# A change to a kernel

A Trainium2 kernel in raw Bass. Each change is traced through the code before it is run; then its result is given, and at the end why.

## The inputs

From the reference program:

~~~python
kernel_name = 'mk_gps_d1_gnn_r32_2ffeb4'
~~~

The reference program's inputs, by name, type and shape:

~~~text
x: float32 [512, 1024]
src: int32 [8192]
dst: int32 [8192]
L0_gnn_W_hh: float32 [2048, 1024]
L0_gnn_b_hh: float32 [1024]
L0_gnn_W_oo: float32 [2048, 1024]
L0_gnn_b_oo: float32 [1024]
L0_gnn_W_ho: float32 [2048, 1024]
L0_gnn_b_ho: float32 [1024]
L0_gnn_W_a: float32 [1024, 1]
L0_gnn_b_a: float32 [1]
L0_gnn_W_hn: float32 [2048, 1024]
L0_gnn_b_hn: float32 [1024]
L0_gnn_W_on: float32 [2048, 1024]
L0_gnn_b_on: float32 [1024]
L0_mix_w_qkv: float32 [1024, 3072]
L0_mix_b_qkv: float32 [3072]
L0_mix_w_proj: float32 [1024, 1024]
L0_mix_b_proj: float32 [1024]
L0_ffn_ln1_g: float32 [1024]
L0_ffn_ln1_b: float32 [1024]
L0_ffn_w1: float32 [128, 1024]
L0_ffn_b1: float32 [128]
L0_ffn_ln2_g: float32 [128]
L0_ffn_ln2_b: float32 [128]
L0_ffn_w2: float32 [1024, 128]
L0_ffn_b2: float32 [1024]
~~~

## The kernel

This version passes the check below. Parts that the changes do not touch are left out, as marked.

~~~python
import numpy as np
import concourse.bass as bass
from concourse import mybir
F32 = mybir.dt.float32
F32R = mybir.dt.float32r
BF16 = mybir.dt.bfloat16
FP16 = mybir.dt.float16
I32 = mybir.dt.int32
U32 = mybir.dt.uint32
ALU = mybir.AluOpType
ACT = mybir.ActivationFunctionType
AX = mybir.AxisListType
RMAX = bass.bass_isa.ReduceOp.max
RADD = bass.bass_isa.ReduceOp.add
P = 128
N = 512
D = 1024
H = 128
HEADS = 16
HD = D // HEADS
MT = N // P
KT = D // P
CW = 512
HALF = KT * CW // 2
E = 8192
ET = E // P
E_HH, E_OO = 256, 1280
T_HO = (E - E_HH - E_OO) // P
T_OO = E_OO // P
T_RAW = T_HO + T_OO
NB = N // P
S_HO = T_HO + NB - 1
S_OO = T_OO + NB - 1
T_GATHERED = S_HO + S_OO
UT = T_GATHERED + E_HH // P
PLACE = 13
LN_EPS = 1e-5
ROUND = 12582912.0
NEG = -3.0e38
TABLES = 8
(HHT0, HHB0, HHT1, HHB1, K0, HN0, V0, HN1, K1, V1, Q0, Q1, ON0, ON1, PR0, PR1,
 BON0, BON1, BHN0, BHN1) = range(TABLES, TABLES + 20)
CHUNKS = TABLES + 20
BIASED = [c for c in range(TABLES) if c % 4 < 2] + [HHT0, HHT1, K0, HN0, V0, HN1, K1, V1, ON0, ON1, PR0, PR1]
STORED = list(range(TABLES)) + [HN0, HN1, ON0, ON1, PR0, PR1]
HH = (HHT0, HHB0, HHT1, HHB1)
ROWS = {c: list(range(MT)) for c in range(CHUNKS)}
ROWS.update({c: [0] for c in (HN0, HN1, BHN0, BHN1)})
ROWS.update({c: [1, 2, 3] for c in (ON0, ON1, BON0, BON1)})
ROWS.update({c: [0, 1] for c in HH})
FIRST = {}
_n = 0
for _c in range(CHUNKS):
    FIRST[_c] = _n
    _n += len(ROWS[_c])
RING = 3
TILES = {4: (0, 1), 5: (2, 3), 6: (2, 3), 7: (2, 3), HHT0: (1, 1), HHB0: (1, 1), HHT1: (1, 1), HHB1: (1, 1), K0: (3, 2), HN0: (0, 1),
         V0: (3, 2), HN1: (0, 1), K1: (3, 2), V1: (3, 2), Q0: (3, 2), Q1: (2, 2), ON0: (2, 2), ON1: (2, 2), PR0: (3, 2)}
assert sum(map(sum, TILES.values())) == T_GATHERED
MAXIMA = {PR1: (0, 36)}
T_EARLY = 36
SLOTS = 5
LAG = 3
LOADED = 4
POOL_ADDS = list(range(T_GATHERED))
HEAD = 4
ORDER = [1, 2, 3, 0]
POWERS = [(ORDER[j], r) for j, r in ((0, "r1"), (0, "r2"), (1, "r1"), (1, "r2"), (0, "r3"), (2, "r1"), (2, "r2"), (1, "r3"),
                                     (3, "r1"), (3, "r2"), (2, "r3"), (3, "r3"))]
USES = [("k", a, j) for a in range(2) for j in range(4)] + [("q", 0, j) for j in range(4)] + [("z", 0, j) for j in range(4)] + \
       [("q", 1, j) for j in range(4)] + [("z", 1, j) for j in range(4)]
ATTEND = {(Q1, 1, 0): [(0, 0), (0, 1)], (Q1, 1, 1): [(0, 2), (0, 3)], (ON0, 1, 0): [(1, 0), (1, 1)], (ON0, 1, 2): [(1, 2), (1, 3)]}
DEN8 = {(Q1, 0, 2): 0, (ON0, 0, 1): 1}
KV_AT = {(HN1, 0, 0): 0, (Q0, 0, 0): 1}
def build(nc, x, src, dst, wt, bias_rows, bq, w_a, b_a, ln1_g, ln1_b, w1, b1, ln2_g, ln2_b, w2, b2, out):
    xn_d = nc.dram_tensor("xn_scratch", (MT, P, D), F32, kind="Internal").ap()
    table_d = nc.dram_tensor("edge_tables", (2 * 2 * N, D), F32, kind="Internal").ap()
    table_tiles = table_d.rearrange("(b m p) d -> b m p d", m=MT, p=P)
    top_d = nc.dram_tensor("node_top", (MT, P, D), F32, kind="Internal").ap()
    mix_d = nc.dram_tensor("mix_out", (MT, P, D), F32, kind="Internal").ap()
    place = [16512]
    def region(nbytes):
        at = place[0]
        place[0] += (nbytes + 31) // 32 * 32
        assert place[0] <= 229344, place[0]
        return at
    def sb(name, shape, dt, at=None):
        size = int(np.prod(shape[1:])) * mybir.dt.size(dt)
        return nc.alloc_sbuf_tensor_at(name, shape, dt, offset=region(size) if at is None else at)
    xT_hi = sb("xT_hi", [P, KT, N], F32R)
    at_xT_lo = region(KT * N * 4)
# ... lines 92 to 97 left out
    w_lo = sb("w_lo", [P, RING, HALF], F32R)
    at_b = region(16384 + 64)
    w1_raw = sb("w1_raw", [P, D], F32, at_b)
    w2_raw = sb("w2_raw", [P, KT, H], F32, at_b + 4096)
    wq_tmp = sb("wq_tmp", [P, D], F32, at_b + 8192)
    feat_raw = sb("feat_raw", [P, 2, 2, D], F32, at_b)
    feat_dst_hi = sb("feat_dst_hi", [P, KT, E_HH], F32R, at_b)
    feat_dst_lo = sb("feat_dst_lo", [P, KT, E_HH], F32R, at_b + 8192)
    kbuf = sb("kbuf", [P, MT, CW], F32, at_b)
    vbuf = sb("vbuf", [P, MT, 4, P + 1], F32, at_b + 8192)
    qT1 = sb("qT1", [P, 4, N], F32, at_b)
    xn_raw = sb("xn_raw", [P, MT, D], F32, at_b)
    top = sb("top", [P, MT, D], F32, at_b)
    q8 = [sb(f"q8_{m}", [P, D], BF16, at_b + 4096 * m) for m in range(MT)]
    q8T = [sb(f"q8T_{m}", [P, KT, P], BF16, at_b + 4096 * m + 2048) for m in range(MT)]
    at_edge = region(4096 + 2048)
    wa_bc = sb("wa_bc", [P, D], F32, at_edge)
    other = sb("other_node", [P, 2, N], BF16, at_edge + 4096)
    hot_src = sb("hot_src", [P, 2, N], FP16, at_edge)
    hot_hi = sb("hot_hi", [P, 2, N], FP16, at_edge + 2048)
    hot_lo = sb("hot_lo", [P, 2, N], FP16, at_edge + 4096)
    at_stage = region(4096)
    stage = sb("stage", [P, 2, CW], F32, at_stage)
    y1 = [sb(f"y1_{m}", [P, H], F32, at_stage + 1024 * m) for m in range(MT)]
    y2 = [sb(f"y2_{m}", [P, H], F32, at_stage + 1024 * m + 512) for m in range(MT)]
    at_big = region(32768 + 16384)
    x_in = sb("x_in", [P, MT, D], F32, at_big)
    xn = sb("xn", [P, MT, D], F32, at_big + 16384)
    rows = sb("gathered_rows", [P, SLOTS, 2, D], F32, at_big)
    last_hi = sb("last_w_hi", [P, HALF], F32R, at_big + 32768)
    last_lo = sb("last_w_lo", [P, HALF], F32R, at_big + 40960)
    hot_place = sb("hot_place", [P, T_RAW, P], FP16, at_big)
    ho_values = sb("ho_values", [P, T_HO, 2, S_HO], FP16, at_big + 16384)
    oo_values = sb("oo_values", [P, T_OO, 2, S_OO], FP16, at_big + 16384 + 11456)
    xn_hi = [sb(f"xn_hi{k}", [P, MT, P], F32R, at_big + 4096 * k) for k in range(KT)]
    xn_lo = [sb(f"xn_lo{k}", [P, MT, P], F32R, at_big + 4096 * k + 2048) for k in range(KT)]
    x2 = sb("x2", [P, MT, D], F32, at_big)
    hbuf = sb("hbuf", [P, MT, D], F32, at_big + 16384)
    at_q = region(8192)
    feat_src_hi = sb("feat_src_hi", [P, KT, E_HH], F32R, at_q)
    qT0 = sb("qT0", [P, 4, N], F32, at_q)
    above = sb("above", [P, 3, ET], F32, at_q)
    in_block = sb("in_block", [P, NB, T_RAW], F32, at_q + 768)
    counted = sb("counted", [P, NB, T_RAW], F32, at_q + 1760)
    placed = sb("placed", [P, NB, T_RAW], F32, at_q + 2752)
    position = sb("position", [P, T_RAW], F32, at_q + 3744)
    tile_no = sb("tile_no", [P, T_RAW], F32, at_q + 4000)
    place_no = sb("place_no", [P, T_RAW], F32, at_q + 4256)
    dst_1 = sb("dst_1", [P, T_RAW], F32, at_q + 4512)
    seg_ends = sb("seg_ends", [P, 2 * NB + 1], F32, at_q + 4768)
    seg_offset = sb("seg_offset", [P, 2 * NB], F32, at_q + 4832)
    seg_tiles = sb("seg_tiles", [P, 2 * NB], F32, at_q + 4864)
    first_tile = sb("first_tile", [P, NB, 2], F32, at_q + 4896)
    seg_rows = sb("seg_rows", [P, 2 * NB], FP16, at_q + 4928)
    same_tile = sb("same_tile", [P, PLACE, S_HO], FP16, at_q + 4960)
    dst_sorted = sb("dst_sorted", [P, T_GATHERED], F32, at_q + 6400)
    block_f = sb("block_f", [P, T_GATHERED], F32, at_q + 6688)
    src_raw = sb("src_raw", [P, ET], F32, at_q + 6976)
    dst_raw = sb("dst_raw", [P, ET], F32, at_q + 7232)
    AT_hi = sb("AT_hi", [P, MT, N], F32R, at_q)
    g1_bc = sb("g1_bc", [P, D], F32, at_q)
    bb1_bc = sb("bb1_bc", [P, D], F32, at_q + 4096)
    oT_hi = [sb(f"oT_hi{k}", [P, N], F32R, (at_b + 8192, at_big + SLOTS * 8192)[k // 4] + 2048 * (k % 4))
             for k in range(KT)]
    oT_lo = [sb(f"oT_lo{k}", [P, N], F32R, (at_q, at_b)[k // 4] + 2048 * (k % 4)) for k in range(KT)]
    at_kv = region(8192)
    feat_src_lo = sb("feat_src_lo", [P, KT, E_HH], F32R, at_kv)
    tmp = sb("tmp", [P, 2, N], F32, at_kv)
    before16 = sb("before16", [P, P], FP16, at_kv)
    ones16 = sb("ones16", [P, P], FP16, at_kv + 256)
    x_part = sb("x_part", [P, MT, CW], F32, at_kv)
    kvb = sb("kvb", [P, KT, P], F32, at_kv + 4096)
    AT_lo = sb("AT_lo", [P, MT, N], F32R, at_kv)
    b2_bc = sb("b2_bc", [P, D], F32, at_kv)
    b1_bc = sb("b1_bc", [P, H], F32, at_kv + 4096)
    g2_bc = sb("g2_bc", [P, H], F32, at_kv + 4608)
    bb2_bc = sb("bb2_bc", [P, H], F32, at_kv + 5120)
    at_braw = region(2048)
    b_raw = sb("b_raw", [P, CW], F32, at_braw)
    q2 = [sb(f"q2_{m}", [P, H], BF16, at_braw + 512 * m) for m in range(MT)]
    q2T = [sb(f"q2T_{m}", [P, P], BF16, at_braw + 512 * m + 256) for m in range(MT)]
# ... lines 179 to 201 left out
    src_row = sb("src_row", [P, T_GATHERED], I32)
    dst_row = sb("dst_row", [P, T_GATHERED], I32)
# ... lines 204 to 226 left out
    bank_low = nc.alloc_psum_tensor("bank_low", [P, NB, CW], F32)
    bank_high = nc.alloc_psum_tensor("bank_high", [P, NB, CW], F32)
    bank = [t[:, i, :] for t in (bank_low, bank_high) for i in range(NB)]
    def sem(name):
        return nc.alloc_semaphore(name)
# ... lines 232 to 252 left out
    stage_stored = [sem(f"stage_stored{s}") for s in range(2)]
    feat_gathered = sem("feat_gathered")
    feat_psum = sem("feat_psum")
    feat_hi_done = sem("feat_hi_done")
    feat_lo_done = sem("feat_lo_done")
    hh_read = sem("hh_read")
    kv_cleared = sem("kv_cleared")
    wsum_done = sem("wsum_done")
    wtot_done = sem("wtot_done")
    wq_done = sem("wq_done")
    wqT_psum = sem("wqT_psum")
    wqT_done = sem("wqT_done")
    seg_ready = sem("seg_ready")
    seg_psum = sem("seg_psum")
    place_ready = sem("place_ready")
    place_psum = sem("place_psum")
    src_landed = [sem(f"src_landed{s}") for s in range(SLOTS)]
    dst_landed = [sem(f"dst_landed{s}") for s in range(SLOTS)]
    row_added = sem("row_added")
    row_added_here = sem("row_added_here")
    first_halves = sem("first_halves")
    edge_dot = sem("edge_dot")
    edge_mask = sem("edge_mask")
    edge_max = sem("edge_max")
    kq_exp_done = sem("kq_exp_done")
    tmp_used = sem("tmp_used")
    kv_psum = sem("kv_psum")
    kvb_done = sem("kvb_done")
    ks_done = sem("ks_done")
    den8_psum = sem("den8_psum")
    rz_done = sem("rz_done")
    att_psum = sem("att_psum")
    zb_copied = sem("zb_copied")
    oT_hi_done = sem("oT_hi_done")
    oT_lo_done = sem("oT_lo_done")
    max_done = sem("max_done")
    mx_gathered = sem("mx_gathered")
# ... lines 290 to 334 left out
    one_up = iota[:, 1:P + 1]
    def f32(ap):
        return ap.bitcast(F32)
    def piece(t, m, g):
        return t[:, 4 * g:4 * g + 4, m * P:(m + 1) * P]
    def piece_psum(m, g):
        return bank[4 + 2 * (m % 2) + g][:, :].rearrange("p (k n) -> p k n", k=4)
    def w_half(c, h):
        if (c, h) == (BON1, 1):
            return last_hi[:, :], last_lo[:, :]
        slot = (2 * c + h) % RING
        return w_hi[:, slot, :], w_lo[:, slot, :]
    def use_of(kind, a, j):
        return USES.index((kind, a, j))
    def bias_no(c):
        return sum(b < c for b in BIASED)
    def evac_no(c, i):
        return FIRST[c] + i + 1 - sum(len(ROWS[b]) for b in HH if b < c)
# ... lines 353 to 365 left out
    def stored_no(c):
        return sum(len(ROWS[b]) for b in STORED if b < c)
# ... lines 368 to 370 left out
    def _(sp):
        def load_x(m):
            sp.dma_start(x_in[:, m, :], x[m]).then_inc(x_loaded[m], 16)
        def load_half(c, h):
            sp.dma_start(raw[:, h, :], wt[c, :, h * HALF:(h + 1) * HALF]).then_inc(raw_loaded[h], 16)
        def load_bias(b):
            for row in (0, 32):
                sp.dma_start(b_raw[row:row + 1, :], bias_rows[b]).then_inc(bias_loaded, 16)
        def store(n_tile, slot, dram, ready=None):
            sp.wait_ge(*(ready or (evac_done, n_tile + HEAD)))
            sp.dma_start(dram, stage[:, slot, :]).then_inc(stage_stored[slot], 16)
        def load_x_part(c):
            col = 0 if c == PR0 else CW
            if c == PR0:
                sp.wait_ge(oT_lo_done, KT)
            else:
                sp.wait_ge(x_added, MT)
            for m in range(MT):
                sp.dma_start(x_part[:, m, :], x[m, :, col:col + CW]).then_inc(x_part_loaded, 16)
# ... lines 390 to 407 left out
        def load_next(c, h):
            sp.wait_ge(w_lo_done, 2 * (c - 1) + h + 1)
            load_half(c, h)
            if h == 0 and c in BIASED:
                sp.wait_ge(bias_lo_done, bias_no(c))
                load_bias(bias_no(c))
# ... lines 414 to 440 left out
        for s in range(2):
            sp.wait_ge(stage_stored[s], 16 * (stored_no(PR1 + 1) // 2))
        sp.wait_ge(xn_lo_done, KT)
        for m in range(MT):
# ... lines 445 to 463 left out
    def _(pool):
# ... lines 465 to 478 left out
        pool.wait_ge(consts_ready, 4)
        for n, row in enumerate((64, 96)):
            if n:
                pool.wait_ge(consts_ready, 5)
            sel_v = sel8[row:row + 8, :, :].rearrange("r j (g e) -> r j g e", g=2)
            pool.affine_select(out=sel_v, in_=sel_v, compare_op=ALU.not_equal, fill=1.0,
                               base=0, pattern=[[-2, 4], [-1, 2], [0, HD]], channel_multiplier=1).then_inc(consts_ready, 1)
        pool.wait_ge(consts_ready, 6)
        for m in range(MT):
            pool.wait_ge(rstd_asked, m + 1)
            pool.tensor_tensor(sm[:, 1, m:m + 1], sm[:, 0, m:m + 1], nhalf[:, 0:1], ALU.pow).then_inc(rstd_done, 1)
        pool.wait_ge(wsum_done, 2)
        pool.partition_all_reduce(wtot[:, :], wsum[:, :], P, RADD).then_inc(wtot_done, 1)
        pool.wait_ge(small_loaded, 16 * 5)
        pool.wait_ge(wq_done, 2)
        pool.wait_ge(xn_stored, 16 * MT)
        for side, index in enumerate((src_i, dst_i)):
            for u in range(2):
                pool.indirect_dma_start(
                    feat_raw[:, side, u, :], None, xn_d.rearrange("m p d -> (m p) d"),
                    bass.IndirectOffsetOnAxis(ap=index[:, T_RAW + u:T_RAW + u + 1].bitcast(U32), axis=0),
                ).then_inc(feat_gathered, 16)
        for s in range(2):
            pool.wait_ge(stage_stored[s], 16 * (4 * MT // 2))
        def gather(t, side, index, landed):
            s, nodes = t % SLOTS, 2 * N if t < S_HO else 4 * N
            pool.indirect_dma_start(
                rows[:, s, side, :], None, table_d[0:nodes, :],
                bass.IndirectOffsetOnAxis(ap=index[:, t:t + 1].bitcast(U32), axis=0),
            ).then_inc(landed[s], 16)
        pool.wait_ge(idx_ready, 5)
        for t in range(T_GATHERED + LAG):
            if t == S_HO:
                for s in range(2):
                    pool.wait_ge(stage_stored[s], 16 * (TABLES * MT // 2))
            if t < T_GATHERED:
                if t >= SLOTS:
                    pool.wait_ge(edge_dot, t + 1 - SLOTS)
                gather(t, 0, src_row, src_landed)
                gather(t, 1, dst_row, dst_landed)
            u = t - LAG
            if u in POOL_ADDS:
                s = u % SLOTS
                pool.wait_ge(src_landed[s], 16 * (u // SLOTS + 1))
                pool.wait_ge(dst_landed[s], 16 * (u // SLOTS + 1))
                pool.tensor_tensor(rows[:, s, 0, :], rows[:, s, 0, :], rows[:, s, 1, :], ALU.add).then_inc(row_added, 1)
        pool.wait_ge(edge_max, UT)
        pool.partition_all_reduce(m_bc[:, :], run[:, :], P, RMAX).then_inc(max_done, 1)
        for c in (PR0, PR1):
            for i in range(MT):
                n = MT * int(c == PR1) + i
                pool.wait_ge(evac_done, evac_no(c, i) + HEAD)
                pool.wait_ge(x_part_loaded, 16 * MT * (1 + int(c == PR1)))
                s = (stored_no(c) + i) % 2
                pool.tensor_tensor(stage[:, s, :], stage[:, s, :], x_part[:, i, :], ALU.add).then_inc(x_added, 1)
        for k in range(KT):
            pool.wait_ge(xn_hi_done, k + 1)
            pool.tensor_tensor(xn_lo[k][:, :, :], xn_raw[:, :, k * P:(k + 1) * P], f32(xn_hi[k][:, :, :]), ALU.subtract).then_inc(xn_lo_done, 1)
        def power(n):
            pool.wait_ge(rstd_asked, n + MT + 1)
            m, which = POWERS[n]
            src_c, dst_c = {"r1": (0, 1), "r2": (2, 3), "r3": (8, 9)}[which]
            pool.tensor_tensor(sm[:, dst_c, m:m + 1], sm[:, src_c, m:m + 1], nhalf[:, 0:1], ALU.pow).then_inc(rstd_done, 1)
        for n, (m, which) in enumerate(POWERS):
            power(n)
            if which == "r2":
                pool.wait_ge(bc_loaded, 16 * 6)
                pool.wait_ge(x2_done, ORDER.index(m) + 1)
                pool.tensor_tensor(x2[:, m, :], x2[:, m, :], b2_bc[:, :], ALU.add).then_inc(xb_done, 1)
    @block.scalar
    def _(act):
# ... lines 550 to 553 left out
        act.dma_start(ba_sb[:, :], b_a.partition_broadcast(P)).then_inc(small_loaded, 16)
        act.dma_start(wa_bc[:, :], w_a.partition_broadcast(P)).then_inc(small_loaded, 16)
        steps = [0]
        def step(ins):
            steps[0] += 1
            ins.then_inc(act_step, 1)
            act.wait_ge(act_step, steps[0])
# ... lines 561 to 573 left out
        def transposed_hi(m):
            for g in range(2):
                act.wait_ge(xT_psum, 2 * m + g + 1)
                act.activation(piece(xT_hi, m, g), piece_psum(m, g), ACT.Copy).then_inc(xT_hi_done, 1)
# ... lines 578 to 586 left out
        def evac_stage(n, slot, free, b):
            act.wait_ge(prod_ready, n + 1 + HEAD)
            if not (isinstance(free, int) and free == 0):
                act.wait_ge(stage_stored[slot], free)
            act.activation(stage[:, slot, :], bank[b][:, :], ACT.Copy).then_inc(evac_done, 1)
        def four_tables(i):
            for c in range(4 * i, 4 * i + 4):
                hi_half(c + 1, 0)
                if c == 0:
                    transposed_hi(3)
                hi_half(c + 1, 1)
                for m in range(MT):
                    evac_stage(4 * c + m, m % 2, 16 * ((4 * c + m) // 2), m)
        def split_feat(side):
            dest = (feat_src_hi, feat_dst_hi)[side]
            act.wait_ge(feat_psum, side + 1)
            for b in range(4):
                act.activation(dest[:, 2 * b:2 * b + 2, :].rearrange("p k e -> p (k e)"), bank[4 + b][:, :], ACT.Copy).then_inc(feat_hi_done, 1)
        four_tables(0)
        split_feat(0)
        four_tables(1)
        def copy_mlp_weights():
            for n, (b, dest) in enumerate(((4, w1T[:, :, :].rearrange("p k h -> p (k h)")), (5, w2T[:, :]))):
                act.wait_ge(wqT_psum, n + 1)
                act.activation(dest, bank[b][:, :].bitcast(BF16), ACT.Copy).then_inc(wqT_done, 1)
        def positive_part(c, i, use, dest, **by):
            t, ps = tmp[:, use % 2, :], bank[bank_of[c, i]][:, :]
            act.wait_ge(prod_ready, FIRST[c] + i + 1 + HEAD)
            if use >= 2:
                act.wait_ge(tmp_used, use - 1)
            neg = by.get("neg", 0.0)
            step(act.activation(t, ps, ACT.Relu, scale=-1.0, bias=neg))
            act.activation(dest, ps, ACT.Relu, bias=by.get("pos", 0.0)).then_inc(evac_done, 1)
            act.activation(t, t, ACT.Exp, scale=-1.0).then_inc(kq_exp_done, 1)
        def copy_kv(a):
            act.wait_ge(kv_psum, a + 1)
            act.wait_ge(kv_cleared, 1)
            for b in range(2):
                pv = bank[6 + b][:, :].rearrange("p (j e) -> p j e", j=2)
                for g in range(2):
                    r = slice(64 * g, 64 * g + 64)
                    act.activation(kvb[r, 4 * a + 2 * b:4 * a + 2 * b + 2, r], pv[r, :, r], ACT.Copy).then_inc(kvb_done, 1)
        def attend(a, j):
            u = use_of("z", a, j)
            act.wait_ge(att_psum, 4 * a + j + 1)
            act.wait_ge(tmp_used, u - 1)
            act.activation(tmp[:, u % 2, :], bank[6 + j % 2][:, :], ACT.Copy).then_inc(zb_copied, 1)
            act.wait_ge(tmp_used, u + 1)
            act.activation(oT_hi[4 * a + j][:, :], qT[a][:, j, :], ACT.Copy).then_inc(oT_hi_done, 1)
        act.wait_ge(dve_consts, 2)
        for c in range(TABLES, BON0):
# ... lines 638 to 670 left out
        def exponents(n, a, b):
            act.wait_ge(ex_asked, n)
            act.activation(ex[:, a:b], ex[:, a:b], ACT.Exp).then_inc(ex_done, 1)
# ... lines 674 to 690 left out
        def copy_qT(j):
            act.wait_ge(qT_psum, j + 1)
            act.activation(q8T[ORDER[j]][:, :, :].rearrange("p k h -> p (k h)"), bank[4][:, :].bitcast(BF16), ACT.Copy).then_inc(qT_done, 1)
        def gelu(j):
            y = y1[ORDER[j]][:, :]
            act.wait_ge(y_read, j + 1)
            act.activation(y, y, ACT.Gelu).then_inc(gelu_done, 1)
        def copy_q2T(j):
            act.wait_ge(q2T_psum, j + 1)
            act.activation(q2T[ORDER[j]][:, :], bank[6][:, 0:P // 2].bitcast(BF16), ACT.Copy).then_inc(q2T_done, 1)
# ... lines 701 to 713 left out
    def _(dve):
        steps = [0]
        asked = [0]
        def step(ins):
            steps[0] += 1
            ins.then_inc(dve_step, 1)
            dve.wait_ge(dve_step, steps[0])
        def ask(ins):
            asked[0] += 1
            ins.then_inc(rstd_asked, 1)
            return asked[0]
# ... lines 725 to 740 left out
        def normalise(m):
            dve.wait_ge(rstd_done, m + 1)
            v, y, a, r = (sm[:, i, m:m + 1] for i in range(4))
            step(dve.tensor_tensor(a, y, y, ALU.mult))
            step(dve.tensor_tensor(a, a, v, ALU.mult))
            step(dve.tensor_scalar(a, a, -0.5, 1.5, ALU.mult, ALU.add))
            step(dve.tensor_tensor(r, y, a, ALU.mult))
            dve.tensor_scalar(xn[:, m, :], x_in[:, m, :], mv[:, m, 0:1], r, ALU.subtract, ALU.mult).then_inc(xn_ready, 1)
        def statistics(m):
            dve.wait_ge(x_loaded[m], 16)
            dve.bn_stats(stats[:, m, 0, :], x_in[:, m, 0:512])
            step(dve.bn_stats(stats[:, m, 1, :], x_in[:, m, 512:1024]))
            step(dve.bn_aggr(mv[:, m, :], stats[:, m, :, :]))
            ask(dve.tensor_scalar(sm[:, 0, m:m + 1], mv[:, m, 1:2], LN_EPS, None, ALU.add))
        def lo_half(c, h):
            if h == 0 and c in BIASED:
                n = bias_no(c)
                dve.wait_ge(bias_hi_done, n + 1)
                dve.tensor_tensor(b_hl[32:64, n % 2, :], b_raw[32:64, :], f32(b_hl[32:64, n % 2, :]), ALU.subtract).then_inc(bias_lo_done, 1)
            hi, lo = w_half(c, h)
            dve.wait_ge(w_hi_done, 2 * c + h + 1)
            dve.tensor_tensor(lo, raw[:, h, :], f32(hi), ALU.subtract).then_inc(w_lo_done, 1)
        def lo_first(h):
            dve.wait_ge(w_hi_done, h + 1)
            dve.tensor_tensor(w_lo[:, h, :], raw[:, h, :], f32(w_hi[:, h, :]), ALU.subtract).then_inc(w_lo_done, 1)
        def transposed_lo(m):
            for g in range(2):
                dve.wait_ge(xT_hi_done, 2 * m + g + 1)
                dve.tensor_tensor(piece(xT_lo, m, g), piece_psum(m, g), f32(piece(xT_hi, m, g)), ALU.subtract).then_inc(xT_lo_done, 1)
# ... lines 770 to 787 left out
        def place_edges():
# ... lines 789 to 808 left out
            step(dve.scalar_tensor_tensor(out=place_no[:, :], in0=tile_no[:, :], scalar=-float(P), in1=position[:, :], op0=ALU.mult, op1=ALU.add))
        def spread(ap, n, w):
            return ap.unsqueeze(2).broadcast_to([P, n, w])
        def along(ap, n, w):
            return ap.unsqueeze(1).broadcast_to([P, n, w])
        def place_rows(t, n):
            cols = slice(t, t + n)
            first, w, values = (0, S_HO, ho_values[:, cols]) if t < T_HO else (S_HO, S_OO, oo_values[:, t - T_HO:t - T_HO + n])
            same = same_tile[:, 0:n, 0:w]
            dve.tensor_tensor(hot_place[:, cols, :], along(one_up, n, P), spread(place_no[:, cols], n, P), ALU.is_equal).then_inc(place_ready, 1)
            step(dve.tensor_tensor(same, along(iota[:, first:first + w], n, w), spread(tile_no[:, cols], n, w), ALU.is_equal))
            dve.tensor_tensor(values[:, :, 0, :], same, spread(src_raw[:, cols], n, w), ALU.mult).then_inc(place_ready, 1)
            dve.tensor_tensor(values[:, :, 1, :], same, spread(dst_1[:, cols], n, w), ALU.mult).then_inc(place_ready, 1)
            dve.wait_ge(place_ready, 3 * (t // PLACE + 1))
        def read_places():
# ... lines 824 to 834 left out
            for k, (first, w) in enumerate(((0, S_HO), (S_HO, S_OO))):
                cols, at = slice(first, first + w), 2 * first
                dve.tensor_copy(src_f[:, cols], bank[6][:, at:at + w])
                dve.tensor_scalar(src_row[:, cols], bank[6][:, at:at + w], float(2 * k * N), None, ALU.add).then_inc(idx_ready, 1)
                step(dve.tensor_scalar(dst_sorted[:, cols], bank[6][:, at + w:at + 2 * w], 1.0, None, ALU.mult))
                dve.tensor_scalar(dst_row[:, cols], dst_sorted[:, cols], 1.0, float((2 * k + 1) * N - 1), ALU.max, ALU.add).then_inc(idx_ready, 1)
            dve.scalar_tensor_tensor(out=dst_f[:, 0:T_GATHERED], in0=block_f[:, :], scalar=-float(P), in1=dst_sorted[:, :],
                                     op0=ALU.mult, op1=ALU.add).then_inc(idx_ready, 1)
# ... lines 843 to 873 left out
        dve.wait_ge(wtot_done, 1)
        step(dve.tensor_scalar(wmean[:, :], wtot[:, :], 1.0 / (H * D), 1e-5, ALU.mult, ALU.max))
        step(dve.reciprocal(wscale[:, :], wmean[:, :]))
        step(dve.tensor_scalar(wback[:, :], wmean[:, :], 1.0 / 127.0, None, ALU.mult))
# ... lines 878 to 883 left out
        place_rows(T_HO, T_OO)
        for n, (w, dest) in enumerate(((w1_raw[:, :], w1T[:, :, :].rearrange("p k h -> p (k h)")), (w2_flat, w2T[:, :]))):
            step(dve.tensor_scalar(wq_tmp[:, :], w, wscale[:, n:n + 1], ROUND, ALU.mult, ALU.add))
            step(dve.tensor_scalar(wq_tmp[:, :], wq_tmp[:, :], ROUND + 1.0, ROUND - 1.0, ALU.min, ALU.max))
            ins = dve.tensor_scalar(dest, wq_tmp[:, :], ROUND, None, ALU.subtract)
            ins.then_inc(wq_done, 1)
            dve.wait_ge(wq_done, n + 1)
        lo_half(3, 1)
        lo_half(4, 0)
        read_places()
        block_of = {}
        def load_blocks(t):
            cols = block_i[0:1, t:t + LOADED]
            _, values = nc.values_load_multi_w_load_instructions(cols, engines=[mybir.EngineType.DVE], min_val=0, max_val=NB - 1)
            block_of.update(zip(range(t, t + LOADED), values))
        def edge_tile(t):
            if t % LOADED == 0:
                catch_up()
                load_blocks(t)
            s, landed = t % SLOTS, 16 * (t // SLOTS + 1)
            mask_others(t)
            if t in POOL_ADDS:
                catch_up()
                dve.wait_ge(row_added, POOL_ADDS.index(t) + 1)
            else:
                dve.wait_ge(src_landed[s], landed)
                dve.wait_ge(dst_landed[s], landed)
                dve.tensor_tensor(rows[:, s, 0, :], rows[:, s, 0, :], rows[:, s, 1, :], ALU.add).then_inc(row_added_here, 1)
                catch_up()
                dve.wait_ge(row_added_here, sum(u not in POOL_ADDS for u in range(t + 1)))
            dve.scalar_tensor_tensor(out=rows[:, s, 0, :], in0=rows[:, s, 0, :], scalar=0.0, in1=wa_bc[:, :], op0=ALU.max, op1=ALU.mult,
                                     accum_out=logit[:, t:t + 1]).then_inc(edge_dot, 1)
            behind.append(t)
        behind = []
        def catch_up():
            if behind:
                take_max(behind.pop())
        def mask_others(t):
            w, nodes = (P, one_up) if t < T_GATHERED else (N, iota[:, :])
            dve.tensor_scalar(other[:, t % 2, 0:w], nodes, dst_f[:, t:t + 1], NEG, ALU.not_equal, ALU.mult).then_inc(edge_mask, 1)
        def take_max(t):
            k = order_of_max[0] = order_of_max[0] + 1
            dve.wait_ge(edge_mask, k)
            if t < T_GATHERED:
                dve.wait_ge(edge_dot, t + 1)
            w = P if t < T_GATHERED else N
            best = run[:, :]
            if t < T_GATHERED:
                best = run[:, :].rearrange("p (b n) -> p b n", n=P)[:, bass.ds(block_of[t], 1), :].rearrange("p b n -> p (b n)")
            dve.scalar_tensor_tensor(out=best, in0=other[:, t % 2, 0:w], scalar=logit[:, t:t + 1], in1=best,
                                     op0=ALU.add, op1=ALU.max).then_inc(edge_max, 1)
            dve.wait_ge(edge_max, k)
        order_of_max = [0]
        next_tile = [0]
        def edge_work(c, h):
            for _ in range(TILES.get(c, (0, 0))[h]):
                edge_tile(next_tile[0])
                next_tile[0] += 1
        def split_feat(side):
            dest, hi = ((feat_src_lo, feat_src_hi), (feat_dst_lo, feat_dst_hi))[side]
            for b in range(4):
                dve.wait_ge(feat_hi_done, 4 * side + b + 1)
                two = (slice(None), slice(2 * b, 2 * b + 2), slice(None))
                dve.tensor_tensor(dest[two].rearrange("p k e -> p (k e)"), bank[4 + b][:, :],
                                  f32(hi[two]).rearrange("p k e -> p (k e)"), ALU.subtract).then_inc(feat_lo_done, 1)
        def hh_logits(half, i):
            c = (HHB0, HHB1)[half]
            catch_up()
            dve.wait_ge(prod_ready, FIRST[c] + i + 1 + HEAD)
            dve.scalar_tensor_tensor(out=other[:, i, :], in0=bank[bank_of[c, i]][:, :], scalar=0.0,
                                     in1=wa_bc[:, half * CW:(half + 1) * CW], op0=ALU.max, op1=ALU.mult,
                                     accum_out=logit_hh[:, half, i:i + 1]).then_inc(hh_read, 1)
            dve.wait_ge(hh_read, 2 * half + i + 1)
        def finish_hh():
            dve.wait_ge(hh_read, 4)
            catch_up()
            step(dve.tensor_tensor(logit[:, T_GATHERED:UT], logit_hh[:, 0, :], logit_hh[:, 1, :], ALU.add))
            for t in (T_GATHERED, T_GATHERED + 1):
                mask_others(t)
            for t in (T_GATHERED, T_GATHERED + 1):
                take_max(t)
# ... lines 965 to 971 left out
        def add_kq(kind, a, j):
            u = use_of(kind, a, j)
            n_exp = {("k", 0): 0, ("k", 1): 4, ("q", 0): 8, ("q", 1): 12}[kind, a] + j
            dest = kbuf[:, j, :] if kind == "k" else qT[a][:, j, :]
            dve.wait_ge(kq_exp_done, n_exp + 1)
            dve.tensor_tensor(dest, dest, tmp[:, u % 2, :], ALU.add).then_inc(tmp_used, 1)
        def spread_ks(a):
            dve.wait_ge(kv_psum, a + 1)
            dve.wait_ge(kvb_done, 4 * (a + 1))
            for b in range(2):
                for g in range(2):
                    r, at = slice(64 * g, 64 * g + 64), 32 * a + 20 * b + g
                    dve.tensor_copy(ks8[r, at:at + 11:10], bank[6 + b][r, P:P + 257:256]).then_inc(ks_done, 1)
        def attend(a, j):
            u = use_of("z", a, j)
            dve.wait_ge(zb_copied, 4 * a + j + 1)
            dve.tensor_tensor(qT[a][:, j, :], bank[4 + j % 2][:, :], tmp[:, u % 2, :], ALU.mult).then_inc(tmp_used, 1)
            dve.wait_ge(oT_hi_done, 4 * a + j + 1)
            dve.tensor_tensor(oT_lo[4 * a + j][:, :], qT[a][:, j, :], f32(oT_hi[4 * a + j][:, :]), ALU.subtract).then_inc(oT_lo_done, 1)
        def invert_den(a):
            dve.wait_ge(den8_psum, a + 1)
            if a:
                dve.wait_ge(att_psum, 4)
            step(dve.tensor_scalar(rz, bank[7][0:8, :], 1e-8, None, ALU.add))
            step(dve.reciprocal(rz, rz))
            step(dve.tensor_copy(rz_hl[64:72, :], rz))
            dve.tensor_tensor(rz_hl[96:104, :], rz, f32(rz_hl[64:72, :]), ALU.subtract).then_inc(rz_done, 1)
        def take_maxima(first, end):
            if first == 0:
                dve.wait_ge(max_done, 1)
                dve.sem_inc(mx_gathered, 2)
            for t in range(first, end):
                take_maximum(t, other[:, t % 2, :])
        def take_maximum(t, thrown_away):
            w, nodes, best = N, iota[:, :], m_bc[:, :]
            if t < T_GATHERED:
                if t % LOADED == 0:
                    load_blocks(t)
                w, nodes = P, one_up
                best = m_bc[:, :].rearrange("p (b n) -> p b n", n=P)[:, bass.ds(block_of[t], 1), :].rearrange("p b n -> p (b n)")
            dve.wait_ge(mx_gathered, t + 1)
            dve.scalar_tensor_tensor(out=thrown_away[:, 0:w], in0=nodes, scalar=dst_f[:, t:t + 1], in1=best,
                                     op0=ALU.is_equal, op1=ALU.mult, accum_out=mx_e[:, t:t + 1]).then_inc(mx_gathered, 1)
# ... lines 1015 to 1049 left out
        def exponents(a, b):
            cols = slice(a, b)
            dve.wait_ge(mx_gathered, b + 2)
            step(dve.tensor_scalar(mx_e[:, cols], mx_e[:, cols], ba_sb[:, 0:1], None, ALU.add))
            step(dve.scalar_tensor_tensor(out=ex[:, cols], in0=logit[:, cols], scalar=ba_sb[:, 0:1], in1=mx_e[:, cols], op0=ALU.add, op1=ALU.subtract))
            dve.tensor_scalar(ex[:, cols], ex[:, cols], 0.0, None, ALU.min).then_inc(ex_asked, 1)
            dve.wait_ge(ex_done, 1 if a == 0 else 2)
            step(dve.tensor_copy(ex16[:, cols], ex[:, cols]))
            step(dve.tensor_copy(ex_hi[:, cols], ex16[:, cols]))
            step(dve.tensor_tensor(ex_lo[:, cols], ex[:, cols], ex_hi[:, cols], ALU.subtract))
        def hot_rows(t, s):
            if t >= 2:
                dve.wait_ge(hot_used, t - 1)
            w, nodes = (P, one_up) if t < T_GATHERED else (N, iota[:, :])
            dve.tensor_scalar(hot_src[:, s, :], iota[:, :], src_f[:, t:t + 1], None, ALU.is_equal).then_inc(hot_done, 1)
            dve.tensor_scalar(hot_hi[:, s, 0:w], nodes, dst_f[:, t:t + 1], ex_hi[:, t:t + 1], ALU.is_equal, ALU.mult).then_inc(hot_done, 1)
            dve.tensor_scalar(hot_lo[:, s, 0:w], nodes, dst_f[:, t:t + 1], ex_lo[:, t:t + 1], ALU.is_equal, ALU.mult).then_inc(hot_done, 1)
        def hot_tiles(first, end):
            for t in range(first, end):
                hot_rows(t, t % 2)
# ... lines 1070 to 1114 left out
        def small(i, m):
            return sm[:, i, m:m + 1]
        def rstd_wait(n):
            dve.wait_ge(rstd_done, n)
        def quantise(h, amax_col, scale_col, back_col, m, which, dest):
            step(dve.tensor_reduce(small(amax_col, m), h, AX.X, ALU.max, apply_absolute_value=True))
            step(dve.tensor_scalar(small(amax_col, m), small(amax_col, m), 1e-5, None, ALU.max))
            step(dve.reciprocal(small(scale_col, m), small(amax_col, m)))
            step(dve.tensor_scalar(small(scale_col, m), small(scale_col, m), 127.0, None, ALU.mult))
            dve.tensor_scalar(small(back_col, m), small(amax_col, m), wback[:, which:which + 1], None, ALU.mult)
            step(dve.tensor_scalar(h, h, small(scale_col, m), ROUND, ALU.mult, ALU.add))
            return dve.tensor_scalar(dest, h, ROUND + 127.0, ROUND, ALU.min, ALU.subtract)
        def asked_no(m, which):
            return MT + POWERS.index((m, which)) + 1
        def norm_in(j):
            m = ORDER[j]
            step(dve.bn_aggr(mv[:, m, :], stats[:, m, :, :]))
            ask(dve.tensor_scalar(small(0, m), mv[:, m, 1:2], LN_EPS, None, ALU.add))
            dve.wait_ge(bc_loaded, 16 * 6)
            dve.scalar_tensor_tensor(out=hbuf[:, m, :], in0=x2[:, m, :], scalar=mv[:, m, 0:1], in1=g1_bc[:, :],
                                     op0=ALU.subtract, op1=ALU.mult).then_inc(x2_done, 1)
        def norm_again(j):
            m = ORDER[j]
            rstd_wait(asked_no(m, "r1"))
            step(dve.tensor_tensor(small(2, m), small(1, m), small(1, m), ALU.mult))
            ask(dve.tensor_scalar(small(2, m), small(2, m), mv[:, m, 1:2], LN_EPS, ALU.mult, ALU.add))
        def quantise_in(j):
            m = ORDER[j]
            h = hbuf[:, m, :]
            rstd_wait(asked_no(m, "r2"))
            step(dve.tensor_tensor(small(3, m), small(3, m), small(1, m), ALU.mult))
            dve.wait_ge(x2_done, j + 1)
            step(dve.scalar_tensor_tensor(out=h, in0=h, scalar=small(3, m), in1=bb1_bc[:, :], op0=ALU.mult, op1=ALU.add))
            quantise(h, 4, 5, 6, m, 0, q8[m][:, :]).then_inc(q_ready, 1)
        def hidden(j):
            m = ORDER[j]
            dve.wait_ge(y_psum, j + 1)
            dve.scalar_tensor_tensor(out=y1[m][:, :], in0=bank[5][:, 0:H], scalar=small(6, m), in1=b1_bc[:, :], op0=ALU.mult,
                                     op1=ALU.add).then_inc(y_read, 1)
        def norm_hidden(j):
            m = ORDER[j]
            y, yn = y1[m][:, :], y2[m][:, :]
            dve.wait_ge(gelu_done, j + 1)
            step(dve.bn_stats(stats[:, m, 0, :], y))
            step(dve.bn_aggr(mv2[:, m, :], stats[:, m, 0, :]))
            ask(dve.tensor_scalar(small(8, m), mv2[:, m, 1:2], LN_EPS, None, ALU.add))
            step(dve.scalar_tensor_tensor(out=yn, in0=y, scalar=mv2[:, m, 0:1], in1=g2_bc[:, :], op0=ALU.subtract, op1=ALU.mult))
        def quantise_hidden(j):
            m = ORDER[j]
            yn = y2[m][:, :]
            rstd_wait(asked_no(m, "r3"))
            step(dve.scalar_tensor_tensor(out=yn, in0=yn, scalar=small(9, m), in1=bb2_bc[:, :], op0=ALU.mult, op1=ALU.add))
            quantise(yn, 10, 11, 12, m, 1, q2[m][:, :]).then_inc(q2_ready, 1)
        def mlp_out(j):
            m = ORDER[j]
            dve.wait_ge(xb_done, j + 1)
            for c in range(2):
                col = slice(c * CW, (c + 1) * CW)
                dve.wait_ge(o_psum, 2 * j + c + 1)
                dve.scalar_tensor_tensor(out=hbuf[:, m, col], in0=bank[7 if c == 0 else 3][:, :], scalar=small(12, m),
                                         in1=x2[:, m, col], op0=ALU.mult, op1=ALU.add).then_inc(o_done, 1)
# ... lines 1176 to 1208 left out
    def _(pe):
# ... lines 1210 to 1212 left out
        def transpose_rows(m):
            pe.wait_ge(xn_ready, m + 1)
            if m >= 2:
                pe.wait_ge(xT_lo_done, 2 * (m - 1))
            for k in range(KT):
                ins = pe.transpose(piece_psum(m, k // 4)[:, k % 4, :], xn[:, m, k * P:(k + 1) * P], ident[:, :])
                if k % 4 == 3:
                    ins.then_inc(xT_psum, 1)
        def split_product(dest, pairs, start, stop):
            last = None
            for i, (lh, ll, rh, rl) in enumerate(pairs):
                last_one = stop and i == len(pairs) - 1
                pe.matmul(dest, lh, rh, start=start and i == 0, stop=False)
                pe.matmul(dest, lh, rl, start=False, stop=False)
                last = pe.matmul(dest, ll, rh, start=False, stop=last_one)
            return last
        def half_product(b, c, h, m, lhs, start, stop, each_k=None):
            hi, lo = w_half(c, h)
            for k in range(4 * h, 4 * h + 4):
                if each_k:
                    each_k(k)
                cols = slice((k % 4) * CW, (k % 4 + 1) * CW)
                pair = (lhs[0][k][:, m * P:(m + 1) * P], lhs[1][k][:, m * P:(m + 1) * P], hi[:, cols], lo[:, cols])
                last = split_product(bank[b][:, :], [pair], start and k % 4 == 0, stop and k % 4 == 3)
            return last
        def half_product_q(b, c, h, i):
            hi, lo = w_half(c, h)
            pairs = []
            for k in range(4 * h, 4 * h + 4):
                cols = slice((k % 4) * CW + i * P, (k % 4) * CW + (i + 1) * P)
                pairs.append((hi[:, cols], lo[:, cols], xT_hi[:, k, :], xT_lo[:, k, :]))
            return split_product(bank[b][:, :], pairs, h == 0, h == 1)
        def add_bias(b, c, start, stop):
            return pe.matmul(bank[b][:, :], ones_b[:, :], b_hl[0:64, bias_no(c) % 2, :], start=start, stop=stop)
        def first_chunk():
            for m in range(MT):
                pe.wait_ge(evac_done, m + 1)
                for h in range(2):
                    last = half_product(m, 0, h, m, xT, h == 0, False, lambda k: wait_first(m, k))
                    if m == MT - 1 and h == 0:
                        last.then_inc(first_halves, 1)
                pe.wait_ge(bias_lo_done, 1)
                add_bias(m, 0, False, True).then_inc(prod_ready, 1)
        def chunk_product(c, lhs, before=None):
            for h in range(2):
                pe.wait_ge(w_lo_done, 2 * c + h + 1)
                for i, m in enumerate(ROWS[c]):
# ... lines 1260 to 1278 left out
                    for a, j in ATTEND.get((c, h, i), ()):
                        attend(a, j)
        def transpose_feat(side):
            pe.wait_ge(feat_gathered, 64)
            if not side:
                pe.wait_ge(idx_ready, 6)
            if side:
                pe.wait_ge(feat_lo_done, 4)
            for k in range(KT):
                for u in range(2):
                    ins = pe.transpose(bank[4 + k // 2][:, (k % 2) * E_HH + u * P:(k % 2) * E_HH + (u + 1) * P],
                                       feat_raw[:, side, u, k * P:(k + 1) * P], ident[:, :])
            ins.then_inc(feat_psum, 1)
        def wait_first(m, k):
            if k == 4 and m < MT - 1:
                transpose_rows(m + 1)
            if k % 4 == 0:
                pe.wait_ge(xT_lo_done, 2 * m + k // 4 + 1)
                if m == 0:
                    pe.wait_ge(w_lo_done, k // 4 + 1)
        def count_rows():
            pe.wait_ge(pool_step, 3)
            pe.wait_ge(seg_ready, 1)
            pe.wait_ge(xT_lo_done, 2 * MT)
            pe.matmul(bank[7][:, 0:2 * NB], before16[:, :], seg_rows[:, :], start=True, stop=True)
            pe.matmul(bank[7][:, 2 * NB:4 * NB], ones16[:, :], seg_rows[:, :], start=True, stop=True).then_inc(seg_psum, 1)
        def sort_edges():
            pe.wait_ge(place_ready, 3 * (T_HO // PLACE + 1))
            for t in range(T_RAW):
                values = ho_values[:, t] if t < T_HO else oo_values[:, t - T_HO]
                out = bank[6][:, 0:2 * S_HO] if t < T_HO else bank[6][:, 2 * S_HO:2 * T_GATHERED]
                last = pe.matmul(out, hot_place[:, t, :], values.rearrange("p v t -> p (v t)"), start=t in (0, T_HO), stop=t in (T_HO - 1, T_RAW - 1))
            last.then_inc(place_psum, 1)
        def four_tables(i):
            for c in range(4 * i, 4 * i + 4):
                if c == 1:
                    count_rows()
                if c == 3:
                    sort_edges()
                if c:
                    chunk_product(c, xT)
                else:
                    first_chunk()
        def transpose_mlp_weights():
            pe.wait_ge(feat_lo_done, 8)
            pe.wait_ge(wq_done, 2)
            for k in range(KT):
                last = pe.transpose(bank[4][:, :].bitcast(BF16)[:, k * P:(k + 1) * P], w1T[:, k, :], ident16[:, :])
            last.then_inc(wqT_psum, 1)
            for k in range(KT):
                last = pe.transpose(bank[5][:, :].bitcast(BF16)[:, k * P:(k + 1) * P], w2T[:, k * H:(k + 1) * H], ident16[:, :])
            last.then_inc(wqT_psum, 1)
        def kv_product(a):
            pe.wait_ge(tmp_used, use_of("k", a, 3) + 1)
            pe.wait_ge(evac_done, evac_no((V0, V1)[a], 3) + HEAD)
            pe.wait_ge(kv_cleared, 2)
            if a:
# ... lines 1336 to 1343 left out
        def den8(a):
            pe.wait_ge(tmp_used, use_of("q", a, 3) + 1)
            pe.wait_ge(ks_done, 8)
            if a:
                pe.wait_ge(rz_done, 1)
                pe.wait_ge(zb_copied, 4)
            for j in range(4):
                pair = 4 * a + j
                last = pe.matmul(bank[7][0:8, :], ks8[:, 8 * pair:8 * pair + 8], qT[a][:, j, :], start=j == 0, stop=j == 3)
            last.then_inc(den8_psum, 1)
# ... lines 1354 to 1366 left out
        def free(c, i):
            reader = bank_free[c, i]
            if reader:
                pe.wait_ge(*((hh_read, reader[1]) if reader[0] == "hh" else (evac_done, reader[1] + HEAD)))
        transpose_rows(0)
        four_tables(0)
# ... lines 1373 to 1375 left out
        for c in range(TABLES, BON0):
# ... lines 1377 to 1380 left out
            lhs = {PR0: oT, PR1: oT, HHT0: feat_src, HHT1: feat_src, HHB0: feat_dst, HHB1: feat_dst}.get(c, xT)
            chunk_product(c, lhs, (lambda k: pe.wait_ge(oT_lo_done, k + 1)) if c == PR0 else None)
            if c == HHB1:
                transpose_mlp_weights()
# ... lines 1385 to 1401 left out
        pe.matmul(bank[7][:, :], zeros[:, :], iota[:, :], start=False, stop=True, skip_group_check=True).then_inc(A_psum, 1)
        pe.wait_ge(evac_done, evac_no(PR1, 3) + HEAD)
        for b in range(NB):
            pe.wait_ge(A_scaled, b + 1)
# ... lines 1406 to 1434 left out
        def down(j):
            m = ORDER[j]
            pe.wait_ge(q2_ready, j + 1)
            if j >= 1:
                pe.wait_ge(q2T_done, j)
            pe.transpose(bank[6][:, 0:P // 2].bitcast(BF16), q2[m][:, :], ident16[:, :]).then_inc(q2T_psum, 1)
            pe.wait_ge(q2T_done, j + 1)
            for c in range(2):
                if j >= 1:
                    pe.wait_ge(o_done, 2 * j + c - 1)
                pe.matmul(bank[7 if c == 0 else 3][:, :], q2T[m][:, :], w2T[:, c * CW:(c + 1) * CW], start=True, stop=True).then_inc(o_psum, 1)
        def bottom(j, c):
            q = 2 * j + c
# ... lines 1448 to 1463 left out
            for h in range(2):
                last = half_product(q % 3, chunk, h, ORDER[j], xT, h == 0, h == 1,
                                    (lambda k: pe.wait_ge(z_lo_done, k + 1)) if q == 0 else None)
            last.then_inc(prod_ready, 1)
        bottom(0, 0)
# ... lines 1469 to 1484 left out
def kernel(**inputs):
    import concourse.bacc as bacc
    from concourse.bass_utils import run_bass_kernel_spmd
    def arr(name):
        return np.ascontiguousarray(inputs[name])
    def chunk(w, col):
        return w[:, col:col + CW].reshape(KT, P, CW).transpose(1, 0, 2).reshape(P, KT * CW)
    def halves(w):
        return [w[0:D], w[D:2 * D]]
# ... lines 1494 to 1508 left out
    rows = []
# ... lines 1510 to 1515 left out
    def edge_cols(name):
        e = arr(name)
        e = np.concatenate([e[E_HH + E_OO:], e[E_HH:E_HH + E_OO], e[:E_HH]])
        return np.ascontiguousarray(e.reshape(ET, P).T)
# ... lines 1520 to 1538 left out
    args = {n: nc.dram_tensor(f"in_{n}", a.shape, mybir.dt.from_np(a.dtype), kind="ExternalInput").ap() for n, a in laid.items()}
    out = nc.dram_tensor("out_x", (MT, P, D), F32, kind="ExternalOutput").ap()
# ... lines 1541 to 1544 left out
~~~

## The check

Each version is built for the chip and then run in the instruction-level simulator with its race detector on. The run must end, and the outputs must be finite and agree with the reference within bounds. A version can fail by a data race, a semaphore race, a deadlock, NaN or inf, wrong values, a read of memory that it has not written, or a refusal by the build. The simulator fills memory that was never written with NaN and refuses most reads of bytes that still belong to an earlier tile.

## Change 1, to the kernel above

~~~diff
--- before.py
+++ after.py
@@ -54,15 +54,17 @@
     FIRST[_c] = _n
     _n += len(ROWS[_c])
 RING = 3
-TILES = {4: (0, 1), 5: (2, 3), 6: (2, 3), 7: (2, 3), HHT0: (1, 1), HHB0: (1, 1), HHT1: (1, 1), HHB1: (1, 1), K0: (3, 2), HN0: (0, 1),
-         V0: (3, 2), HN1: (0, 1), K1: (3, 2), V1: (3, 2), Q0: (3, 2), Q1: (2, 2), ON0: (2, 2), ON1: (2, 2), PR0: (3, 2)}
+TILES = {5: (2, 3), 6: (2, 2), 7: (3, 2), HHT0: (1, 1), HHB0: (1, 2), HHT1: (1, 1), HHB1: (1, 1),
+         K0: (3, 2), HN0: (0, 1), V0: (2, 3), HN1: (0, 1), K1: (2, 2), V1: (3, 2), Q0: (2, 3), Q1: (2, 2),
+         ON0: (2, 2), ON1: (1, 2), PR0: (2, 6)}
 assert sum(map(sum, TILES.values())) == T_GATHERED
 MAXIMA = {PR1: (0, 36)}
 T_EARLY = 36
-SLOTS = 5
-LAG = 3
+SLOTS = 8
+LAG = 2
+SECOND = 2
 LOADED = 4
-POOL_ADDS = list(range(T_GATHERED))
+ADDED_HERE = [t for t in range(T_GATHERED) if t % 3 == 2]
 HEAD = 4
 ORDER = [1, 2, 3, 0]
 POWERS = [(ORDER[j], r) for j, r in ((0, "r1"), (0, "r2"), (1, "r1"), (1, "r2"), (0, "r3"), (2, "r1"), (2, "r2"), (1, "r3"),
@@ -123,7 +125,8 @@
     at_big = region(32768 + 16384)
     x_in = sb("x_in", [P, MT, D], F32, at_big)
     xn = sb("xn", [P, MT, D], F32, at_big + 16384)
-    rows = sb("gathered_rows", [P, SLOTS, 2, D], F32, at_big)
+    rows = sb("gathered_rows", [P, SLOTS, D], F32, at_big)
+    dst_rows = sb("gathered_dst", [P, SECOND, D], F32, at_big + SLOTS * 4096)
     last_hi = sb("last_w_hi", [P, HALF], F32R, at_big + 32768)
     last_lo = sb("last_w_lo", [P, HALF], F32R, at_big + 40960)
     hot_place = sb("hot_place", [P, T_RAW, P], FP16, at_big)
@@ -157,7 +160,7 @@
     AT_hi = sb("AT_hi", [P, MT, N], F32R, at_q)
     g1_bc = sb("g1_bc", [P, D], F32, at_q)
     bb1_bc = sb("bb1_bc", [P, D], F32, at_q + 4096)
-    oT_hi = [sb(f"oT_hi{k}", [P, N], F32R, (at_b + 8192, at_big + SLOTS * 8192)[k // 4] + 2048 * (k % 4))
+    oT_hi = [sb(f"oT_hi{k}", [P, N], F32R, (at_b + 8192, at_big + 40960)[k // 4] + 2048 * (k % 4))
              for k in range(KT)]
     oT_lo = [sb(f"oT_lo{k}", [P, N], F32R, (at_q, at_b)[k // 4] + 2048 * (k % 4)) for k in range(KT)]
     at_kv = region(8192)
@@ -268,7 +271,6 @@
     place_psum = sem("place_psum")
     src_landed = [sem(f"src_landed{s}") for s in range(SLOTS)]
     dst_landed = [sem(f"dst_landed{s}") for s in range(SLOTS)]
-    row_added = sem("row_added")
     row_added_here = sem("row_added_here")
     first_halves = sem("first_halves")
     edge_dot = sem("edge_dot")
@@ -500,28 +502,32 @@
                 ).then_inc(feat_gathered, 16)
         for s in range(2):
             pool.wait_ge(stage_stored[s], 16 * (4 * MT // 2))
-        def gather(t, side, index, landed):
-            s, nodes = t % SLOTS, 2 * N if t < S_HO else 4 * N
+        def gather(t, dest, index, landed, op=ALU.bypass):
+            nodes = 2 * N if t < S_HO else 4 * N
             pool.indirect_dma_start(
-                rows[:, s, side, :], None, table_d[0:nodes, :],
-                bass.IndirectOffsetOnAxis(ap=index[:, t:t + 1].bitcast(U32), axis=0),
-            ).then_inc(landed[s], 16)
+                dest, None, table_d[0:nodes, :],
+                bass.IndirectOffsetOnAxis(ap=index[:, t:t + 1].bitcast(U32), axis=0), compute_op=op,
+            ).then_inc(landed, 16)
         pool.wait_ge(idx_ready, 5)
         for t in range(T_GATHERED + LAG):
             if t == S_HO:
                 for s in range(2):
                     pool.wait_ge(stage_stored[s], 16 * (TABLES * MT // 2))
             if t < T_GATHERED:
+                s = t % SLOTS
                 if t >= SLOTS:
                     pool.wait_ge(edge_dot, t + 1 - SLOTS)
-                gather(t, 0, src_row, src_landed)
-                gather(t, 1, dst_row, dst_landed)
+                gather(t, rows[:, s, :], src_row, src_landed[s])
+                if t in ADDED_HERE:
+                    n = ADDED_HERE.index(t)
+                    if n >= SECOND:
+                        pool.wait_ge(row_added_here, n + 1 - SECOND)
+                    gather(t, dst_rows[:, n % SECOND, :], dst_row, dst_landed[s])
             u = t - LAG
-            if u in POOL_ADDS:
+            if u >= 0 and u not in ADDED_HERE:
                 s = u % SLOTS
                 pool.wait_ge(src_landed[s], 16 * (u // SLOTS + 1))
-                pool.wait_ge(dst_landed[s], 16 * (u // SLOTS + 1))
-                pool.tensor_tensor(rows[:, s, 0, :], rows[:, s, 0, :], rows[:, s, 1, :], ALU.add).then_inc(row_added, 1)
+                gather(u, rows[:, s, :], dst_row, dst_landed[s], ALU.add)
         pool.wait_ge(edge_max, UT)
         pool.partition_all_reduce(m_bc[:, :], run[:, :], P, RMAX).then_inc(max_done, 1)
         for c in (PR0, PR1):
@@ -902,16 +908,18 @@
                 load_blocks(t)
             s, landed = t % SLOTS, 16 * (t // SLOTS + 1)
             mask_others(t)
-            if t in POOL_ADDS:
-                catch_up()
-                dve.wait_ge(row_added, POOL_ADDS.index(t) + 1)
-            else:
+            row = rows[:, s, :]
+            if t in ADDED_HERE:
+                n = ADDED_HERE.index(t)
                 dve.wait_ge(src_landed[s], landed)
                 dve.wait_ge(dst_landed[s], landed)
-                dve.tensor_tensor(rows[:, s, 0, :], rows[:, s, 0, :], rows[:, s, 1, :], ALU.add).then_inc(row_added_here, 1)
+                dve.tensor_tensor(row, row, dst_rows[:, n % SECOND, :], ALU.add).then_inc(row_added_here, 1)
                 catch_up()
-                dve.wait_ge(row_added_here, sum(u not in POOL_ADDS for u in range(t + 1)))
-            dve.scalar_tensor_tensor(out=rows[:, s, 0, :], in0=rows[:, s, 0, :], scalar=0.0, in1=wa_bc[:, :], op0=ALU.max, op1=ALU.mult,
+                dve.wait_ge(row_added_here, n + 1)
+            else:
+                catch_up()
+                dve.wait_ge(dst_landed[s], landed)
+            dve.scalar_tensor_tensor(out=row, in0=row, scalar=0.0, in1=wa_bc[:, :], op0=ALU.max, op1=ALU.mult,
                                      accum_out=logit[:, t:t + 1]).then_inc(edge_dot, 1)
             behind.append(t)
         behind = []
~~~

### Trace

1. The hunks, in order.
 - TILES moves edge tiles between chunk halves. SLOTS goes 5→8 and LAG 3→2. SECOND=2 is new, and ADDED_HERE replaces POOL_ADDS.
 - `rows` becomes [P, 8, D] at at_big. `dst_rows` [P, 2, D] is new at at_big+32768.
 - oT_hi's second base becomes the literal at_big+40960.
 - Semaphore `row_added` goes.
 - Pool: `gather` takes a destination, a semaphore and an op. The pool add becomes an accumulating gather issued LAG iterations later, except for ADDED_HERE tiles, which gather into dst_rows.
 - DVE: added tiles use `dst_rows[:, n % SECOND, :]`; other tiles wait only on `dst_landed[s]`.

2. Constants. T_HO = 6656/128 = 52, T_OO = 10, S_HO = 55, S_OO = 13, T_GATHERED = 68. The new TILES sum is 5+4+5 = 14 for chunks 5 to 7, then HH 2+3+2+2 → 23, K0 28, HN0 29, V0 34, HN1 35, K1 39, V1 44, Q0 49, Q1 53, ON0 57, ON1 60, PR0 68. The assert holds. Chunk 4 is missing from the dictionary, and `TILES.get(c, (0, 0))` covers it.

3. Space. rows takes 8·4096 = 32768 bytes. dst_rows takes 8192, from 32768 to 40960. The old rows took 5·8192 = 40960. The region is unchanged, and oT_hi[4..7] keeps its address, since 5·8192 = 40960. SLOTS adds six semaphores (three slots, two each) and one is dropped. The count stays plausible against the 256 in the Trainium skill's overview, though the full total is not printed.

4. Do the first gathers overwrite bytes still in use? hot_place fills 0 to 15872, ho_values and oo_values lie within 16384 to 28360, and x_in and xn lie in 0 to 32768. Pool issues gathers only after `pool.wait_ge(idx_ready, 5)`. Those five increments include the two src_row and two dst_row writes in `read_places`. They consume bank 6, which sort_edges filled from the hot matrices after the PE transposes of xn. The wait that opens read_places is in left-out lines. The old ring also covered all 40960 bytes before its first edge_dot wait, so the initial footprint is the same. Pool itself has already waited for xn_stored.

5. Reuse of rows. At t=8, slot 0, pool waits `edge_dot >= t + 1 - SLOTS` = 1, which is tile 0's dot. At t=31, slot 7, it waits 24, tile 23's dot. At t=67, slot 3, it waits 60, tile 59's dot, also slot 3. The dot is the last access to the row; take_max reads `other`, `logit` and `run`. Closed.

6. Is the accumulate ordered behind the plain gather? The DMA page of the Trainium skill says that two DMAs on one queue are unordered and that an accumulate can lose a write landing in between. The code has `pool.wait_ge(src_landed[s], 16 * (u // SLOTS + 1))` before `gather(u, ..., ALU.add)`. For u=0 the wait is 16 on slot 0. For u=9 it is 32 on slot 1, whose second increment belongs to tile 9. For u=67 it is 16·9 = 144 on slot 3, and slot 3 holds tiles 3, 11, ..., 67, nine of them. The full count means the data has landed.

7. Could src_landed or dst_landed be met by another tile's increments? Every tile sends exactly one src and one dst completion to its slot. Tile t+8 is issued only after tile t's dot, and that dot follows `dve.wait_ge(dst_landed[s], landed)`. For accumulated tiles, dst completion also implies src completion, because the accumulate was issued behind the src wait. For added tiles DVE waits both. So each slot has at most one src and one dst DMA in flight, with no mixing.

8. dst_rows reuse. ADDED_HERE is 2, 5, 8, ..., 65. For t=2 and t=5 (n=0, 1) nothing is waited for. At t=8, n=2, slot 0, pool waits `row_added_here >= 1`, which tile 2's tensor_tensor raises. At t=65, n=21, slot 1, it waits 20, which is n=19 and also slot 1. The increment sits on the instruction that reads dst_rows. DVE then waits n+1 before its dot reads row. Both directions close.

9. Can the waits form a cycle? Pool at t=8 needs dot 0 and add 2. Tile 0's accumulate goes out in iteration 2 and tile 1's in iteration 3, while tile 2's dst goes out in iteration 2 itself. All precede iteration 8. In general, pool at added t needs DVE's add of t-6. That needs tile t-7 finished, and its accumulate was issued in iteration t-5 at the latest. The edge_dot wait needs tile t-8, issued by iteration t-6. No cycle.

10. The tables wait at t=55. Before it pool has issued accumulates up to u=52. Tiles 53 and 54 may be pending. DVE reaches tile 53 only in ON0, while the table stores need DVE only through chunk 7, which covers tiles 0 to 13. The wait can be met. The 2N bound for t<55 holds for the late accumulates too, since `nodes` follows u's own argument t: u=54, issued in iteration 56, uses 2N and reads only early tables.

11. Loop tail. Iterations 68 and 69 handle u=66 and u=67. 66%3=0 and 67%3=1, so both are accumulated. The last added tile, 65, was gathered at t=65. For t=0 and 1, u is negative and `u >= 0` guards it. Every tile gets exactly one dst.

12. PR0's (2, 6). Act's PR0 evacuation needs stage slots, freed by stores behind pool's x_added, which comes behind edge_max UT. Would six tiles in PR0 half 1 block that? They need only gathers, dots and take_max, none of which depends on x_added. The old list also had tiles in that half, so the order of DVE work around it keeps its shape and only the count grows.

13. DVE ordering in edge_tile. mask_others(t) writes `other[t % 2]` while t-1 is behind in the other half; t-2's take_max was already waited for with `edge_max, k`. In the added branch catch_up follows the add; in the other it precedes the wait. Both run before the dot is appended to `behind`. When t%4==0, catch_up precedes load_blocks, so block_of for t-1 is used first. hh_logits calls catch_up before writing `other`, so HHB0's extra tile is safe.

14. Legality of the accumulate. The DMA page of the Trainium skill gives per-element accumulate to SWDGE, issued from GpSimd. Here pool issues it, F32 table to F32 SBUF, no cast. Each destination partition is named once, and repeated source indices are allowed. The sum is src+dst in fp32 as before. Whether the builder takes `compute_op` on a gather is not stated there, but nothing speaks against it.

15. Later tenants of at_big. last_hi (32768 to 40960) overlapped old slot 4 and now overlaps dst_rows, last read at tile 65. Its weight half is (BON1, 1), whose raw load follows w_lo_done of BON0, probably well after PR0's tiles; the DVE loop is left out.

16. Weighing. No fault is found. The riskiest new access is the accumulate onto rows[:, s, :], closed by pool's src_landed wait before issue and by DVE's dst_landed wait before the dot. What remains is builder acceptance of the accumulating gather and the hidden ordering for last_hi. The forecast is a pass.

Verdict before the run: it passes the check (chance of passing: 85 in 100).

### Result

The version passed the check. It also gave the right result on a Trainium2 chip.

## Why change 1 passed

A near version deadlocked:

~~~text
DeadlockException: Deadlock detected!
simulate(): machine quiescent with 11 timeline(s) still parked — deadlock:
  Core 0: SP waits for PL, PL waits for DVE, DVE waits for ACT, ACT waits for SP.
  Core 0: SP is stuck at I-468 (DMACopy, kernel.py:383): x_added (Sem195) is 0 and must be >= 1. PL I-1132 (TensorTensor, kernel.py:539) would add 1, but comes 3 instructions after I-1129, where PL is stuck; 7 more instructions would add to it.
[cut]
~~~

From that version to this one:

~~~diff
--- before.py
+++ after.py
@@ -57,5 +57,5 @@
 TILES = {5: (2, 3), 6: (2, 2), 7: (3, 2), HHT0: (1, 1), HHB0: (1, 2), HHT1: (1, 1), HHB1: (1, 1),
          K0: (3, 2), HN0: (0, 1), V0: (2, 3), HN1: (0, 1), K1: (2, 2), V1: (3, 2), Q0: (2, 3), Q1: (2, 2),
-         ON0: (2, 2), ON1: (1, 2), PR0: (2, 3), PR1: (2, 1)}
+         ON0: (2, 2), ON1: (1, 2), PR0: (2, 6)}
 assert sum(map(sum, TILES.values())) == T_GATHERED
 MAXIMA = {PR1: (0, 36)}
~~~

The easiest place to break was the end of the tile schedule. Pool runs `pool.wait_ge(edge_max, UT)`, with UT = 68 + 2 = 70, before any PR0 addition that raises `x_added`. The line that keeps this right is `ON0: (2, 2), ON1: (1, 2), PR0: (2, 6)}`: all 68 tiles are handled by the end of PR0, so no tile waits behind DVE work of PR1.

The near version had `PR0: (2, 3), PR1: (2, 1)`. Only 65 tiles plus two HH maxima, 67, were available before PR1's tiles. The message says SP is stuck with `x_added` at 0. Pool's addition comes three instructions after I-1129, likely the `edge_max` wait. DVE waits for ACT, likely for a high weight half before the last of PR1's tiles. ACT waits for SP, likely for `stage_stored`. SP's store waits for `x_added`, which closes the ring. The exact DVE and ACT waits are in lines left out. The rule comes from the code and the message.

The accumulating gather is held by Pool's full `src_landed` wait before issue, and its reader by `dst_landed`. The DMA page of the Trainium skill requires such a completion wait.

The trace in hindsight. The forecast was right. Steps 6 and 7 closed the accumulate. Step 12 met the critical place: it named the `edge_max` and `x_added` chain, but asked only what the tiles need, not which ACT waits precede them on DVE's queue. It therefore did not show why PR0 is early enough.

Step 10 is false in "Tiles 53 and 54 may be pending": 53 % 3 = 2, so both its gathers were issued in iteration 53, and only 54's accumulate is pending. The conclusion stands.

Steps 4, 12 and 15 rested partly on left-out lines, and 15 on "probably". The result settles that the builder accepts `compute_op` on this gather and that reusing `last_hi` brought no reported race.

To carry over. When consumer work is moved between phases of a software pipeline, find the wait for its total count and check that the last item is not queued behind a phase that itself needs what follows that wait.
